# Pipelined four-layer graph network stack with attention and weighted output

A Trainium2 kernel in raw Bass, and a series of changes to it. Each change is traced through the code, then its result is given.

The kernel processes graphs in groups of `G = 4`, and each round works on up to five groups at once, at the stages named next, front, mid, late and tail. Every engine has its own `body(r)` and instruction stream: sync moves data, PE forms products and transposes in the eight banks of `ps`, and the scalar, vector and GpSimd engines copy, normalise and combine the results. Most large products are made of three passes over high and low parts, with the pass that needs the late low part issued last. The streams are ordered by the semaphores in `S`, most of which rise by `G` per round. `Round._value` turns a stage and an offset into the awaited count, drops the wait for counts of zero or less, and caps it at `total` while the pipeline drains.

## The inputs

The reference program's inputs, by name, type and shape:

~~~text
x: float32 [128, 128, 256]
adj: float32 [128, 128, 128]
L0_gnn_W1: float32 [512, 256]
L0_gnn_b1: float32 [512]
L0_gnn_gamma: float32 [512]
L0_gnn_beta: float32 [512]
L0_gnn_W2: float32 [256, 512]
L0_gnn_b2: float32 [256]
L1_gnn_W: float32 [256, 256]
L1_gnn_a: float32 [512, 1]
L2_gnn_Wv: float32 [256, 256]
L2_gnn_bv: float32 [256]
L2_gnn_aw: float32 [512, 1]
L2_gnn_ab: float32 [1]
L2_gnn_Wk: float32 [3, 256, 256]
L2_gnn_bk: float32 [3, 256]
L3_gnn_W_qk: float32 [128, 256]
L3_gnn_W_v: float32 [256, 256]
~~~

## The kernel

This version passes the check below. Parts that the changes do not touch are left out, as marked.

~~~python
from contextlib import ExitStack
import concourse.bass as bass
from concourse import mybir
F32 = mybir.dt.float32
F32R = mybir.dt.float32r
ALU = mybir.AluOpType
ACT = mybir.ActivationFunctionType
AX_X = mybir.AxisListType.X
EPS_LN = 1e-5
EPS_SUM = 1e-12
SLOPE = 0.2
NEG_INF = -9.0e15
TINY = 1.2e-38
EMPTY = 1e-30
P = 128
class Round:
    def __init__(self, i, groups, G, steady=False):
        self.i, self.G, self.total, self.steady = i, G, groups * G, steady
        def has(n):
            return steady or 0 <= n < groups
        self.has_next, self.has_front, self.has_mid = has(i + 1), has(i), has(i - 1)
        self.has_late, self.has_tail = has(i - 2), has(i - 3)
    def _value(self, n, k):
        v = n * self.G + k
        if self.steady:
            return v
        return None if v <= 0 else min(v, self.total)
    def next(self, k):
        return self._value(self.i + 1, k)
    def front(self, k):
        return self._value(self.i, k)
    def mid(self, k):
        return self._value(self.i - 1, k)
    def late(self, k):
        return self._value(self.i - 2, k)
    def tail(self, k):
        return self._value(self.i - 3, k)
    def loads(self, n):
        return (n + 1) * 16
def wait(eng, sem, value):
    if value is not None:
        eng.wait_ge(sem, value)
def gnn_stack(nc, x, adjT, w1T, w2T, cols, rows, l1_w, l2_wv, l2_wk, wvT, wqkT, out):
    N, C, D = x.shape
    DH = w1T.shape[1]
    KC = D // P
    HC = DH // P
    G = 4
    GROUPS = N // G
    PAIRS = G // 2
    FIRST_STEADY = 4
    ATT = wqkT.shape[1] // 2
    assert C == P and G * C == 512 and GROUPS > FIRST_STEADY + 1
    K2, K1, K0, KALL = 0, D + 2, 2 * D + 2, 3 * D + 2
    R = {}
# ... lines 56 to 60 left out
    ROWS = at
    with ExitStack() as ctx:
        def sb(name, *shape):
            return ctx.enter_context(nc.sbuf_tensor(name, [P, *shape], F32))
        def split(name, *shape):
            return [ctx.enter_context(nc.sbuf_tensor(f"{name}_{part}", [P, *shape], F32R)) for part in ("hi", "lo")]
        def sem(name):
            return ctx.enter_context(nc.semaphore(name))
        ps = ctx.enter_context(nc.psum_tensor("ps", [P, 8, 512], F32))
# ... lines 70 to 165 left out
        s_ready s_copied deg_a deg_b deg_ready rd_spread gt_ready nm0 nmr_ready filled res0_ready
        yT_ready yT_copied yT_lo u_ready hT_ready hT_hi hT_lo sq_step sq_half sq_done hs_half hs_done hsums_ready zr_ready hst_ready hm_a hvar_ready vare_h rsh_ready z_ready
        c2_ready x1_ready st1 ag1 h1_ready var1 rs1_ready
        h1T_ready h1T_copied h1T_lo wh_ready wh12_ready b1_spread q_ready lz lr_ready pT_ready rz_ready whs_ready
        att_ready el_ready ea_ready x2_ready
        st2 ag2 h2_ready var2 rs2_ready h2T_ready h2T_copied h2T_lo p2_ready p2_copied sij_ready sjc_a sjc_ready b2_spread zb_ready zb5_ready eb_ready al_ready
        p1_ready p1_copied ap_ready rsum_a rsum_ready z1_ready p0_ready p0_copied p0b_ready az_ready vb_ready relu_ready x3_ready x3_moved
        st3 ag3 h3_ready var3 rs3_ready h3T_ready h3T_copied h3T_lo vqk_ready vqk_copied ak_ready qak_ready w_ready
        wT_ready wmax_ready wex_ready wz_ready wn_ready wback_ready wcol_ready vw_ready x4_ready
        """.split()
        S = {n: sem(n) for n in names}
# ... lines 177 to 187 left out
        def group(t, n):
            if isinstance(n, int):
                return t[n * G:(n + 1) * G].rearrange("g p d -> p g d")
            return t[bass.ds(n * G, G)].rearrange("g p d -> p g d")
        @block.sync
        def _(sp):
            def chunked(w):
                return w.rearrange("(c p) n -> p c n", p=P)
            def spread_row(name):
                a, n = R[name]
                return rows[:, a:a + n].broadcast_to((P, n))
# ... lines 199 to 208 left out
            def body(r):
                if r.has_next:
                    if r.steady or r.i >= 0:
# ... lines 212 to 216 left out
                        sp.dma_start(x_in[:], group(x, r.i + 1)).then_inc(S["x_loaded"], 16)
                if r.has_tail:
                    wait(sp, S["x4_ready"], r.tail(G))
                    sp.dma_start(group(out, r.i - 3), x4[:]).then_inc(S["stored"], 16)
                if r.has_mid:
                    wait(sp, S["al_ready"], r.mid(G))
                    wait(sp, S["ak_ready"], r.late(G))
# ... lines 224 to 230 left out
        def _(pe):
            def product(dst, lhsT, rhs, chunks):
                for c in range(chunks):
                    last = pe.matmul(dst, lhsT(c), rhs(c), start=(c == 0), stop=(c == chunks - 1))
                return last
            def split_product(dst, lhsT, rhs, chunks, late, *lo_ready):
                high_passes(dst, lhsT, rhs, chunks, late)
                for sem_, value in lo_ready:
                    wait(pe, sem_, value)
                return low_pass(dst, lhsT, rhs, chunks, late)
            def high_passes(dst, lhsT, rhs, chunks, late):
                for a, b in ((0, 0), (late, 1 - late)):
                    for c in range(chunks):
                        pe.matmul(dst, lhsT(a, c), rhs(b, c), start=(a == b == c == 0), stop=False)
            def low_pass(dst, lhsT, rhs, chunks, late):
                for c in range(chunks):
                    last = pe.matmul(dst, lhsT(1 - late, c), rhs(late, c), start=False, stop=(c == chunks - 1))
                return last
# ... lines 249 to 261 left out
            def spread(dst, col):
                return pe.transpose(dst, col.broadcast_to((P, P)), ident[:])
            def next_d(r):
                pe.wait_ge(S["deg_ready"], r.next(G))
                wait(pe, S["vb_ready"], r.mid(2))
                for g in range(G):
                    last = spread(ps[:, 0, g * C:(g + 1) * C], deg[:, 2, g:g + 1])
                last.then_inc(S["rd_spread"], G)
            def next_y(r, c):
                wait(pe, S["vb_ready"], r.mid(G))
                if c == 0:
                    wait(pe, S["q_ready"], r.front(G))
                else:
                    wait(pe, S["vqk_copied"], r.late(3))
                pe.wait_ge(S["gt_ready"], r.next(G))
                for g in range(G):
                    pe.wait_ge(S["h0_ready"], r.next(g + 1))
                    last = product(ps[:, 1 + c, g * C:(g + 1) * C], lambda k: h0[:, g, c * P:(c + 1) * P],
                                   lambda k: gt[:, g, :], 1)
                last.then_inc(S["yT_ready"], 2)
            U_BANKS = (5, 6, 7, 1)
            def front_w1(r, hc):
                pe.wait_ge(S["yT_copied"], r.front(G))
                if hc < 3:
                    wait(pe, S["whs_ready"], r.mid(hc + 2))
                else:
                    wait(pe, S["yT_lo"], r.front(2))
                split_product(ps[:, U_BANKS[hc], :], lambda a, c: w1s[a][:, c, hc * P:(hc + 1) * P],
                              lambda b, c: yTs[b][:, c, :], KC,
                              1, (S["yT_lo"], r.front(G))).then_inc(S["u_ready"], 1)
            def late_h3(r, b):
                wait(pe, S["p1_copied"], r.mid(2 * b + 2))
                if b == 0:
                    wait(pe, S["hT_ready"], r.front(G))
                transposes(S["h3_ready"], r.late, (1, 2), S["h3T_ready"], b)
            def mid_h2(r, b):
                pe.wait_ge(S["x2_ready"], r.mid(2 * b + 2))
                transposes(S["h2_ready"], r.mid, (0, 4), S["h2T_ready"], b)
            def front_h1(r, b):
                wait(pe, S["vqk_copied"], r.late(b + 1))
                wait(pe, S["hT_hi"], r.front(b + 2))
                transposes(S["h1_ready"], r.front, (6, 7), S["h1T_ready"], b)
            def transposes(h_ready, value, banks, ready, b):
                for g in (2 * b, 2 * b + 1):
                    pe.wait_ge(h_ready, value(g + 1))
                    for c in range(KC):
                        last = pe.transpose(ps[:, banks[b], ((g % 2) * KC + c) * P:((g % 2) * KC + c + 1) * P],
                                            h[:, g, c * P:(c + 1) * P], ident[:])
                    last.then_inc(ready, 1)
            def mid_p2(r, g):
                pe.wait_ge(S["h2T_copied"], r.mid(2 * (g // 2) + 2))
                if g == 0:
                    pe.wait_ge(S["h2T_lo"], r.mid(G))
                else:
                    wait(pe, S["hT_hi"], r.front(g))
                split_product(ps[:, 4 + g, 0:D + 2], lambda a, c: h2Ts[a][:, g, c, :],
                              lambda b, c: wl2s[b][:, c, K2:K2 + D + 2], KC,
                              0, (S["h2T_lo"], r.mid(2 * (g // 2) + 2))).then_inc(S["p2_ready"], 1)
            def mid_p1(r, g):
                if g < 2:
                    wait(pe, S["hT_ready"], r.front(G))
                else:
                    wait(pe, S["wcol_ready"], r.tail(G))
                pe.wait_ge(S["h2T_copied"], r.mid(2 * (g // 2) + 2))
                split_product(ps[:, 1 + g // 2, (g % 2) * D:(g % 2 + 1) * D], lambda a, c: h2Ts[a][:, g, c, :],
                              lambda b, c: wl2s[b][:, c, K1:K1 + D], KC,
                              0, (S["h2T_lo"], r.mid(2 * (g // 2) + 2))).then_inc(S["p1_ready"], 1)
            def mid_b2(r):
                pe.wait_ge(S["sij_ready"], r.mid(G))
                pe.wait_ge(S["p2_copied"], r.mid(1))
                for g in range(G):
                    last = spread(ps[:, 4, g * C:(g + 1) * C], sij[:, g, 1:2])
                last.then_inc(S["b2_spread"], G)
            Z_BANKS = (3, 5)
            def front_w2(r, g):
                b = g // 2
                if b == 0:
                    wait(pe, S["wex_ready"], r.tail(G))
                else:
                    wait(pe, S["p2_copied"], r.mid(2))
                pe.wait_ge(S["hT_hi"], r.front(G))
                split_product(ps[:, Z_BANKS[b], (g % 2) * D:(g % 2 + 1) * D],
                              lambda a, c: hTs[a][:, c, g * C:(g + 1) * C], lambda b, c: w2s[b][:, c, :], HC,
                              0, (S["hT_lo"], r.front(G))).then_inc(S["zr_ready"], 1)
            def front_sums(r, g):
                pe.wait_ge(S["hs_done"], r.front(G))
                pe.wait_ge(S["sq_done"], r.front(G))
                if g == 0:
                    wait(pe, S["h2T_lo"], r.mid(2))
                for k, t in enumerate((hs, sq)):
                    last = product(ps[:, 0, 2 * g + k:2 * g + k + 1], lambda c: t[:, 0, g * C:(g + 1) * C],
                                   lambda c: ones[:, 0:1], 1)
                last.then_inc(S["hsums_ready"], 1)
            def mid_ap(r, g):
                pe.wait_ge(S["al_ready"], r.mid(G))
                pe.wait_ge(S["p2_copied"], r.mid(g + 1))
                wait(pe, *((S["hvar_ready"], r.front(G)), (S["h3T_lo"], r.late(2)), (S["h3T_lo"], r.late(G)),
                           (S["z_ready"], r.front(2)))[g])
                if not r.has_late and 0 < g < 3:
                    wait(pe, S["p1_copied"], r.mid(2 * g))
                product(ps[:, g, 0:D + 1], lambda c: alT[:, g, :], lambda c: p2[:, g, :],
                        1).then_inc(S["ap_ready"], 1)
            VQK_BANKS = (6, 7, 2, 3)
            def late_vqk(r, g):
                if not r.has_mid and g == 2:
                    pe.wait_ge(S["h3T_lo"], r.late(G))
                pe.wait_ge(S["h3T_copied"], r.late(2 * (g // 2) + 2))
                wait(pe, *((S["p2_copied"], r.mid(3)), (S["p2_copied"], r.mid(G)), (S["p0_copied"], r.mid(2)),
                           (S["p0_copied"], r.mid(G)))[g])
                split_product(ps[:, VQK_BANKS[g], 0:D + 2 * ATT], lambda a, c: h3Ts[a][:, g, c, :],
                              lambda b, c: wl3s[b][:, c, :], KC,
                              0, (S["h3T_lo"], r.late(2 * (g // 2) + 2))).then_inc(S["vqk_ready"], 1)
            def front_c2(r, g):
                pe.wait_ge(S["z_ready"], r.front(2 * (g // 2) + 2))
                if g < 2:
                    wait(pe, S["zb_ready"], r.mid(G))
                product(ps[:, 4 + g // 2, (g % 2) * D:(g % 2 + 1) * D], lambda c: gt[:, g, :],
                        lambda c: z[:, g, :], 1).then_inc(S["c2_ready"], 1)
            def mid_az(r, g):
                pe.wait_ge(S["z1_ready"], r.mid(g + 1))
                product(ps[:, g // 2, (g % 2) * D:(g % 2 + 1) * D], lambda c: alT[:, g, :],
                        lambda c: p1[:, g, :], 1).then_inc(S["az_ready"], 1)
            def mid_p0(r, g):
                pe.wait_ge(S["z1_ready"], r.mid(3 + g // 2))
                split_product(ps[:, 2 + g // 2, (g % 2) * D:(g % 2 + 1) * D], lambda a, c: h2Ts[a][:, g, c, :],
                              lambda b, c: wl2s[b][:, c, K0:K0 + D], KC,
                              0, (S["h2T_lo"], r.mid(G))).then_inc(S["p0_ready"], 1)
            def front_wh(r, b):
                free = ((S["deg_ready"], r.next(G)), (S["deg_ready"], r.next(G)), (S["h1T_lo"], r.front(2)),
                        (S["h1T_lo"], r.front(G)))
                pe.wait_ge(S["h1T_copied"], r.front(2 * b + 2))
                parts = [(ps[:, 4 + g, 0:D + 2], lambda a, c, g=g: h1Ts[a][:, g, c, :],
                          lambda b, c: wl1s[b][:, c, :], KC, 0) for g in (2 * b, 2 * b + 1)]
# ... lines 395 to 414 left out
                    wait(pe, S["gt_ready"], r.next(G))
                    wait(pe, S["vb_ready"], r.mid(2))
                product(ps[:, 4 * (g // 2), (g % 2) * D:(g % 2 + 1) * D], lambda c: pT[:, g, :],
                        lambda c: wh[:, g, :], 1).then_inc(S["att_ready"], 1)
            def late_ak(r):
                pe.wait_ge(S["vqk_copied"], r.late(G))
                pe.wait_ge(S["adj_l_loaded"], r.loads(r.i - 2))
                for g in range(G):
                    last = product(ps[:, 3, g * ATT:(g + 1) * ATT], lambda c: adj_l[:, g, :],
                                   lambda c: vqk[:, g, D + ATT:D + 2 * ATT], 1)
                last.then_inc(S["ak_ready"], G)
            def late_turn(r):
                pe.wait_ge(S["w_ready"], r.late(G))
                pe.transpose(ps[0:G, 3, 256:256 + C], wrow[:], ident[:]).then_inc(S["wT_ready"], G)
            def tail_turn(r):
                pe.wait_ge(S["wn_ready"], r.tail(G))
                wait(pe, S["yT_lo"], r.front(G))
                pe.transpose(ps[:, 2, 0:G], wex[0:G, :], ident[0:G, 0:G]).then_inc(S["wback_ready"], G)
            def body(r):
                if r.has_front:
                    front_w1(r, 0)
                    front_w1(r, 1)
                    front_w1(r, 2)
                    front_w1(r, 3)
                if r.has_mid:
                    mid_h2(r, 0)
                    mid_h2(r, 1)
                if not r.steady and r.i == 0:
                    pe.wait_ge(S["set_dve"], 1)
                    pe.wait_ge(S["set_pool"], 1)
                if r.has_front:
                    front_w2(r, 0)
                    front_w2(r, 1)
                if r.has_tail:
                    tail_turn(r)
                if r.has_mid:
                    mid_p2(r, 0)
                    mid_p2(r, 1)
                    mid_p2(r, 2)
                    mid_p2(r, 3)
                    mid_p1(r, 0)
                    mid_p1(r, 1)
                if r.has_front:
                    front_sums(r, 0)
                    front_sums(r, 1)
                if r.has_mid:
                    mid_b2(r)
                    mid_p1(r, 2)
                if r.has_front:
                    front_sums(r, 2)
                    front_sums(r, 3)
                if r.has_mid:
                    mid_p1(r, 3)
                if r.has_late:
                    late_h3(r, 0)
                if r.has_front:
                    front_w2(r, 2)
                if r.has_late:
                    late_h3(r, 1)
                if r.has_front:
                    front_w2(r, 3)
                if r.has_late:
                    late_vqk(r, 0)
                if r.has_mid:
                    mid_ap(r, 0)
                    mid_ap(r, 1)
                    mid_ap(r, 2)
                    mid_ap(r, 3)
                if r.has_late:
                    late_vqk(r, 1)
                if r.has_front:
# ... lines 486 to 488 left out
                    front_c2(r, 3)
                if r.has_mid:
                    mid_az(r, 0)
                    mid_az(r, 1)
# ... lines 493 to 496 left out
                if r.has_next:
                    next_s(r, 0)
                    next_s(r, 1)
                if r.has_mid:
                    mid_p0(r, 2)
                if r.has_front:
                    front_h1(r, 0)
                    front_h1(r, 1)
                if r.has_mid:
                    mid_p0(r, 3)
                if r.has_front:
# ... lines 508 to 511 left out
                if r.has_front:
                    front_b1(r)
                if r.has_late:
                    late_vqk(r, 2)
                    late_vqk(r, 3)
                if r.has_next:
                    next_y(r, 0)
                    next_y(r, 1)
                if r.has_late:
                    late_ak(r)
                if r.has_front:
# ... lines 523 to 525 left out
                    front_att(r, 3)
                if r.has_late:
                    late_turn(r)
            pe.wait_ge(S["consts_made"], 4)
            rounds(pe, body, setup)
        @block.scalar
        def _(act):
            def scaled(dst, src, scale):
                return act.activation(dst, src, ACT.Copy, scale=scale)
            def copy_vqk(r, g, b):
                act.wait_ge(S["rs3_ready"], r.late(G))
                act.wait_ge(S["vqk_ready"], r.late(g + 1))
                scaled(vqk[:, g, :], ps[:, b, 0:D + 2 * ATT], rs[:, 3, g:g + 1]).then_inc(S["vqk_copied"], 1)
            def square(r, k):
                act.wait_ge(S["hT_ready"], r.front(2 * k + 2))
                act.activation(sq[:, 2 * k:2 * k + 2, :], hT[:, 2 * k:2 * k + 2, :],
                               ACT.Square).then_inc(S["sq_step"], G // 2)
            U_BANKS = (5, 6, 7, 1)
            def copy_u(r, hc):
                act.wait_ge(S["u_ready"], r.front(hc + 1))
                kinds = [(hT, "hT_ready"), (hTs[0], "hT_hi")]
                for dst, ready in kinds[::-1] if hc == HC - 1 else kinds:
                    act.activation(dst[:, hc, :], ps[:, U_BANKS[hc], :], ACT.Relu,
                                   bias=cols_sb[:, 0, hc:hc + 1]).then_inc(S[ready], 1)
            def tail_exp(r):
                act.wait_ge(S["wmax_ready"], r.tail(G))
                act.activation(wex[0:G, :], ps[0:G, 3, 256:256 + C], ACT.Exp, bias=wsm[0:G, 0:1],
                               accum_out=wsm[0:G, 1:2]).then_inc(S["wex_ready"], G)
            def copy_h2T(r, b):
                act.wait_ge(S["h2T_ready"], r.mid(2 * b + 2))
                act.activation(h2Ts[0][:, 2 * b:2 * b + 2], ps[:, 4 * b, :], ACT.Relu).then_inc(S["h2T_copied"], 2)
            def copy_h1T(r, b):
                act.wait_ge(S["h1T_ready"], r.front(2 * b + 2))
                act.activation(h1Ts[0][:, 2 * b:2 * b + 2], ps[:, 6 + b, :], ACT.Relu).then_inc(S["h1T_copied"], 2)
            def weigh(r, b):
                act.wait_ge(S["wcol_ready"], r.tail(G))
                if r.steady or r.i > 3:
                    act.wait_ge(S["stored"], r.loads(r.i - 4))
                for g in (2 * b, 2 * b + 1):
                    scaled(x4[:, g, :], vqk[:, g, 0:D], wcol[:, g:g + 1]).then_inc(S["vw_ready"], 1)
            def copy_p2(r, g):
                act.wait_ge(S["sij_ready"], r.mid(G))
                scaled(p2[:, g, 0:D], ps[:, 4 + g, 0:D], rs[:, 2, g:g + 1]).then_inc(S["p2_copied"], 1)
# ... lines 569 to 577 left out
            def keep_x3(r):
                wait(act, S["x4_ready"], r.tail(G))
                act.wait_ge(S["x3_ready"], r.late(G))
                act.activation(x3[:], x3n[:], ACT.Copy).then_inc(S["x3_moved"], G)
            def norm_x(r, b):
                act.wait_ge(S["nmr_ready"], r.next(G))
                wait(act, S["res0_ready"], r.front(G))
                for g in (2 * b, 2 * b + 1):
                    act.activation(h0[:, g, :], x_in[:, g, :], ACT.Relu, bias=nmr[:, 1, g:g + 1],
                                   scale=rs[:, 0, g:g + 1]).then_inc(S["h0_ready"], 1)
            def copy_s(r, b):
                act.wait_ge(S["s_ready"], r.next(2 * b + 2))
                act.activation(s_sb[:, 2 * b:2 * b + 2, :],
                               ps[:, 4 + b, 0:2 * (C + 1)].rearrange("p (g c) -> p g c", g=2)[:, :, 0:C],
                               ACT.Copy).then_inc(S["s_copied"], 2)
            def relu_p0(r):
                act.wait_ge(S["vb_ready"], r.mid(G))
                act.activation(p0[:], p0[:], ACT.Relu).then_inc(S["relu_ready"], G)
            def softmax(r, b):
                act.wait_ge(S["lr_ready"], r.front(2 * b + 2))
                for g in (2 * b, 2 * b + 1):
                    act.activation(pT[:, g, :], pT[:, g, :], ACT.Exp, bias=qmax[:, g:g + 1],
                                   accum_out=zsum[:, g:g + 1]).then_inc(S["pT_ready"], 1)
            def elu_exp(r, b):
                act.wait_ge(S["ea_ready"], r.front(2 * b + 2))
                act.activation(ps[:, 4 * b, :], ps[:, 4 * b, :], ACT.Exp).then_inc(S["el_ready"], 2)
            def copy_h3T(r, b):
                act.wait_ge(S["h3T_ready"], r.late(2 * b + 2))
                act.activation(h3Ts[0][:, 2 * b:2 * b + 2], ps[:, 1 + b, :], ACT.Relu).then_inc(S["h3T_copied"], 2)
            def copy_yT(r, c):
                act.wait_ge(S["yT_ready"], r.next(2 * c + 2))
                act.activation(yTs[0][:, c, :], ps[:, 1 + c, :], ACT.Copy).then_inc(S["yT_copied"], 2)
            def copy_p1(r, b):
                act.wait_ge(S["rs2_ready"], r.mid(G))
                act.wait_ge(S["p1_ready"], r.mid(2 * b + 2))
                for g in (2 * b, 2 * b + 1):
                    scaled(p1[:, g, :], ps[:, 1 + b, (g % 2) * D:(g % 2 + 1) * D],
                           rs[:, 2, g:g + 1]).then_inc(S["p1_copied"], 1)
            def copy_p0(r, b):
                wait(act, S["x3_ready"], r.late(G))
                act.wait_ge(S["p0_ready"], r.mid(2 * b + 2))
                for g in (2 * b, 2 * b + 1):
                    scaled(p0[:, g, :], ps[:, 2 + b, (g % 2) * D:(g % 2 + 1) * D],
                           rs[:, 2, g:g + 1]).then_inc(S["p0_copied"], 1)
            def body(r):
                if r.has_front:
                    copy_u(r, 0)
                if r.has_tail:
                    tail_exp(r)
                if r.has_front:
                    copy_u(r, 1)
                    copy_u(r, 2)
                    copy_u(r, 3)
                if r.has_mid:
                    copy_h2T(r, 0)
                    copy_h2T(r, 1)
                if not r.steady and r.i == 0:
                    act.wait_ge(S["set_dve"], 1)
                if r.has_front:
                    square(r, 0)
                    square(r, 1)
                if r.has_tail:
                    weigh(r, 0)
                    weigh(r, 1)
                if r.has_mid:
                    copy_p2(r, 0)
                    copy_p2(r, 1)
# ... lines 645 to 649 left out
                    copy_p1(r, 1)
                if r.has_late:
                    copy_h3T(r, 0)
                    copy_h3T(r, 1)
                    keep_x3(r)
                if r.has_next:
                    norm_x(r, 0)
                    norm_x(r, 1)
                if r.has_late:
                    copy_vqk(r, 0, 6)
                    copy_vqk(r, 1, 7)
                if r.has_mid:
                    copy_p0(r, 0)
                if r.has_next:
                    copy_s(r, 0)
                    copy_s(r, 1)
                if r.has_front:
                    copy_h1T(r, 0)
                    copy_h1T(r, 1)
                if r.has_mid:
                    copy_p0(r, 1)
                    relu_p0(r)
                if r.has_late:
                    copy_vqk(r, 2, 2)
                if r.has_front:
                    softmax(r, 0)
                if r.has_late:
                    copy_vqk(r, 3, 3)
                if r.has_front:
# ... lines 679 to 697 left out
        def _(pool):
            def rsqrt(layer, src, ready, value, mid, done):
                pool.wait_ge(ready, value)
                pool.tensor_scalar(var_e[:, layer, :], src, 0.0, EPS_LN, ALU.max, ALU.add).then_inc(mid, G)
                pool.wait_ge(mid, value)
                pool.tensor_tensor(rs[:, layer, :], var_e[:, layer, :], neg_half[:], ALU.pow).then_inc(done, G)
            def front_lo(r, hc):
                pool.wait_ge(S["hT_hi"], r.front(hc + 1))
                pool.wait_ge(S["hT_ready"], r.front(hc + 1))
                pool.tensor_tensor(hTs[1][:, hc, :], hT[:, hc, :], hTs[0][:, hc, :],
                                   ALU.subtract).then_inc(S["hT_lo"], 1)
            def add_squares(r, k):
                pool.wait_ge(S["sq_step"], r.front(2 * k + 2))
                pool.tensor_tensor(sq[:, 2 * k, :], sq[:, 2 * k, :], sq[:, 2 * k + 1, :],
                                   ALU.add).then_inc(S["sq_half"], G // 2)
            def join_squares(r):
                pool.wait_ge(S["sq_half"], r.front(G))
                pool.tensor_tensor(sq[:, 0, :], sq[:, 0, :], sq[:, 2, :], ALU.add).then_inc(S["sq_done"], G)
            def add_h(r, k):
                pool.wait_ge(S["hT_ready"], r.front(3 + k))
                pool.tensor_tensor(hs[:, k, :], hT[:, k, :], hT[:, 2 + k, :], ALU.add).then_inc(S["hs_half"], G // 2)
            def join_h(r):
                pool.wait_ge(S["hs_half"], r.front(G))
                pool.tensor_tensor(hs[:, 0, :], hs[:, 0, :], hs[:, 1, :], ALU.add).then_inc(S["hs_done"], G)
            def add_x4(r, b):
                s = slice(2 * b, 2 * b + 2)
                pool.wait_ge(S["vw_ready"], r.tail(2 * b + 2))
                pool.tensor_tensor(x4[:, s], x4[:, s], x3[:, s], ALU.add).then_inc(S["x4_ready"], 2)
            def shift_x(r):
# ... lines 727 to 731 left out
            def mask_edges(r):
                pool.wait_ge(S["adj_m_loaded"], r.loads(r.i - 1))
                pool.wait_ge(S["zb_ready"], r.mid(G))
                pool.tensor_tensor(alT[:], zb[:], adj_m[:], ALU.mult).then_inc(S["al_ready"], G)
            def add_xb(r, b):
                s = slice(2 * b, 2 * b + 2)
                pool.wait_ge(S["x_loaded"], r.loads(r.i + 1))
                pool.tensor_tensor(xb[:, s], x_in[:, s], b2m1[:].rearrange("p (a d) -> p a d", a=1)
                                   .broadcast_to((P, 2, D)), ALU.add).then_inc(S["xb_ready"], 2)
# ... lines 741 to 746 left out
            def add_res0(r, b):
                s = slice(2 * b, 2 * b + 2)
                pool.wait_ge(S["h0_ready"], r.next(2 * b + 2))
                pool.wait_ge(S["xb_ready"], r.next(2 * b + 2))
                pool.tensor_tensor(res0[:, s], xb[:, s], h0[:, s], ALU.add).then_inc(S["res0_ready"], 2)
# ... lines 752 to 770 left out
                def low(hi, lo, raw, n):
                    pool.wait_ge(S["weights_hi"], n)
                    pool.tensor_tensor(lo, raw, hi, ALU.subtract).then_inc(S["weights_lo"], 1)
# ... lines 774 to 782 left out
            def body(r):
                if r.has_front:
# ... lines 785 to 787 left out
                    front_lo(r, 3)
                if r.has_mid:
                    rsqrt(2, mv[:, 2, :, 1], S["ag2"], r.mid(G), S["var2"], S["rs2_ready"])
                if r.has_front:
                    add_h(r, 0)
# ... lines 793 to 796 left out
                    join_squares(r)
                if r.has_late:
                    rsqrt(3, mv[:, 3, :, 1], S["ag3"], r.late(G), S["var3"], S["rs3_ready"])
                if r.has_front:
                    rsqrt(4, hmean[:, 1, :], S["hvar_ready"], r.front(G), S["vare_h"], S["rsh_ready"])
                if r.has_mid:
                    mask_edges(r)
                if r.has_next:
                    rsqrt(0, mv[:, 0, :, 1], S["ag0"], r.next(G), S["var0"], S["rs0_ready"])
                    shift_x(r)
                if r.has_tail:
                    add_x4(r, 0)
                    add_x4(r, 1)
                if r.has_next:
                    add_xb(r, 0)
                    add_xb(r, 1)
                if r.has_mid:
                    add_bias(r, 0)
                if r.has_front:
                    rsqrt(1, mv[:, 1, :, 1], S["ag1"], r.front(G), S["var1"], S["rs1_ready"])
                if r.has_mid:
                    add_bias(r, 1)
                    add_x3(r, 0)
# ... lines 820 to 826 left out
        def _(dve):
            def low(parts, where, src):
                return dve.tensor_tensor(parts[1][where], src, parts[0][where], ALU.subtract)
            def low_of_relu(parts, where, src):
                return dve.scalar_tensor_tensor(parts[1][where], src, 0.0, parts[0][where].bitcast(F32), ALU.max,
                                                ALU.subtract)
            def y_low(copied, c):
                dve.wait_ge(S["yT_copied"], copied)
                low(yTs, (slice(None), c), ps[:, 1 + c, :]).then_inc(S["yT_lo"], 2)
            def setup():
# ... lines 837 to 845 left out
                def row(name):
                    a, n = R[name]
                    return raw_rows[:, a:a + n]
# ... lines 849 to 853 left out
                def dot(dst, a, b):
                    dve.tensor_tensor_reduce(scrap, a, b, 1.0, 0.0, ALU.mult, ALU.add, dst).then_inc(S["folded"], 1)
                    step[0] += 1
                    dve.wait_ge(S["folded"], step[0])
# ... lines 858 to 887 left out
                dve.wait_ge(S["set_pool"], 1)
            def moments(layer, src, value, st, ag, before=None, tail=None):
                for g in range(G + 2):
                    if 1 <= g <= G:
# ... lines 892 to 896 left out
                    elif g == G:
                        (tail or fill)(G - 2)
                    if 1 <= g <= G:
                        dve.bn_aggr(mv[:, layer, g - 1, :], stats[:, layer, g - 1, :]).then_inc(ag, 1)
                    if tail and 2 <= g < G:
                        tail(g - 2)
                    elif tail and g > G:
                        tail(G - 1)
            def fill(g):
                dve.memset(c0[:, 0:1], 0.0).then_inc(S["filled"], 1)
            def centred(layer, src, dst, value, st, ag, done, before=None):
                def tail(g):
                    dve.wait_ge(ag, value(g + 1))
                    dve.tensor_scalar(dst[:, g, :], src[:, g, :], mv[:, layer, g, 0:1], None, ALU.subtract, ALU.add,
                                      accum_out=unread[:, layer, g:g + 1]).then_inc(done, 1)
                moments(layer, src, value, st, ag, before, tail)
            def next_count(r):
                dve.wait_ge(S["adj_f_loaded"], r.loads(r.i + 1))
# ... lines 915 to 918 left out
            def next_inverse(r):
                dve.wait_ge(S["counted"], r.next(G))
                dve.reciprocal(cnt[:, 1, :], cnt[:, 0, :]).then_inc(S["inv_b"], G)
# ... lines 922 to 927 left out
            def next_moments(r):
                dve.wait_ge(S["x_loaded"], r.loads(r.i + 1))
                moments(0, x_in, r.next, S["st0"], S["ag0"])
            def next_penalty(r):
                dve.wait_ge(S["adj_f_loaded"], r.loads(r.i + 1))
                dve.tensor_scalar(pen[:], adj_f[:], 0.5, NEG_INF, ALU.is_le, ALU.mult).then_inc(S["pen_ready"], G)
            def degrees():
                return ps[:, 4:6, 0:2 * (C + 1)].rearrange("p b (g c) -> p b g c", g=2)[:, :, :, C]
            def degree_bounds(r):
                dve.wait_ge(S["s_copied"], r.next(G))
                dve.tensor_scalar(deg[:, 0, :].rearrange("p (b g) -> p b g", b=2), degrees(), TINY, None,
                                  ALU.max).then_inc(S["deg_a"], G)
            def degree_inverse(r):
                dve.wait_ge(S["deg_a"], r.next(G))
                dve.reciprocal(deg[:, 1, :], deg[:, 0, :]).then_inc(S["deg_b"], G)
# ... lines 943 to 963 left out
            def mid_columns(r):
                dve.wait_ge(S["rs2_ready"], r.mid(G))
                dve.wait_ge(S["p2_ready"], r.mid(G))
                dve.tensor_tensor(sij[:], ps[:, 4:8, D:D + 2], rs[:, 2, :].rearrange("p (g a) -> p g a", a=1)
# ... lines 968 to 984 left out
            def mid_z1(r, g):
                dve.wait_ge(S["rsum_ready"], r.mid(G))
                dve.wait_ge(S["p1_copied"], r.mid(g + 1))
                dve.scalar_tensor_tensor(p1[:, g, :], ps[:, g, 0:D], rsum[:, 1, g:g + 1], p1[:, g, :], ALU.mult,
                                         ALU.add).then_inc(S["z1_ready"], 1)
# ... lines 990 to 1033 left out
            def front_max(r, b):
                s = slice(2 * b, 2 * b + 2)
                dve.wait_ge(S["lz"], r.front(2 * b + 2))
                dve.tensor_reduce(qmax[:, s], pT[:, s, :], AX_X, ALU.max, negate=True).then_inc(S["lr_ready"], 2)
# ... lines 1038 to 1042 left out
            def front_inverse(r, b):
                s = slice(2 * b, 2 * b + 2)
                dve.wait_ge(S["pT_ready"], r.front(2 * b + 2))
                dve.reciprocal(rz[:, s], zsum[:, s]).then_inc(S["rz_ready"], 2)
# ... lines 1047 to 1051 left out
            def late_weights(r):
                dve.wait_ge(S["ak_ready"], r.late(G))
                dve.tensor_tensor(qak[:], ps[:, 3, 0:G * ATT].rearrange("p (g d) -> p g d", g=G),
                                  vqk[:, :, D:D + ATT], ALU.mult).then_inc(S["qak_ready"], G)
            def late_sum(r):
                dve.wait_ge(S["qak_ready"], r.late(G))
                dve.tensor_reduce(wrow[:], qak[:], AX_X, ALU.add).then_inc(S["w_ready"], G)
            def tail_max(r):
                dve.wait_ge(S["wT_ready"], r.tail(G))
                dve.tensor_reduce(wsm[0:G, 0:1], ps[0:G, 3, 256:256 + C], AX_X, ALU.max,
                                  negate=True).then_inc(S["wmax_ready"], G)
            def tail_out(r):
                dve.wait_ge(S["wback_ready"], r.tail(G))
                dve.tensor_copy(wcol[:], ps[:, 2, 0:G]).then_inc(S["wcol_ready"], G)
            SPLIT_PAIR = "p (g c n) -> p g c n"
            def pair(b):
                return slice(None), slice(2 * b, 2 * b + 2)
            def mid_low(r, b):
                dve.wait_ge(S["h2T_copied"], r.mid(2 * b + 2))
                low_of_relu(h2Ts, pair(b), ps[:, 4 * b, :].rearrange(SPLIT_PAIR, c=KC, g=2)).then_inc(S["h2T_lo"], 2)
            def front_low(r, b):
                dve.wait_ge(S["h1T_copied"], r.front(2 * b + 2))
                low_of_relu(h1Ts, pair(b), ps[:, 6 + b, :].rearrange(SPLIT_PAIR, c=KC, g=2)).then_inc(S["h1T_lo"], 2)
            def tail_norm(r):
                dve.wait_ge(S["wex_ready"], r.tail(G))
                dve.reciprocal(wsm[0:G, 2:3], wsm[0:G, 1:2]).then_inc(S["wz_ready"], G)
                dve.wait_ge(S["wz_ready"], r.tail(G))
                dve.tensor_scalar(wex[0:G, :], wex[0:G, :], wsm[0:G, 2:3], None, ALU.mult, ALU.add,
                                  accum_out=wsm[0:G, 3:4]).then_inc(S["wn_ready"], G)
            def mid_ln2(r):
                dve.wait_ge(S["x2_ready"], r.mid(G))
                dve.wait_ge(S["h1T_ready"], r.mid(G))
                centred(2, x2, h, r.mid, S["st2"], S["ag2"], S["h2_ready"])
            def late_ln3(r):
                dve.wait_ge(S["x3_ready"], r.late(G))
                wait(dve, S["h2T_ready"], r.mid(G))
                centred(3, x3n, h, r.late, S["st3"], S["ag3"], S["h3_ready"])
            def late_low(r, b):
                dve.wait_ge(S["h3T_copied"], r.late(2 * b + 2))
                low_of_relu(h3Ts, pair(b), ps[:, 1 + b, :].rearrange(SPLIT_PAIR, c=KC, g=2)).then_inc(S["h3T_lo"], 2)
            def body(r):
                if r.has_mid:
                    elu_low(r, 0)
                if r.has_front and (r.steady or r.i > 0):
                    y_low(r.front(G), 1)
                if r.has_mid:
                    elu_low(r, 1)
                if r.has_tail:
                    tail_max(r)
                if r.has_mid:
                    elu_high(r, 0)
                    elu_high(r, 1)
                    mid_ln2(r)
                if r.has_tail:
                    tail_norm(r)
                if r.has_mid:
                    mid_low(r, 0)
                    mid_low(r, 1)
                if r.has_tail:
                    tail_out(r)
                if r.has_next:
                    next_moments(r)
                if r.has_mid:
                    mid_columns(r)
                if r.has_late:
                    late_ln3(r)
                if r.has_mid:
                    mid_edges(r)
                if r.has_front:
                    front_variance(r)
                if r.has_late:
                    late_low(r, 0)
                if r.has_front:
                    front_z(r, 0)
                if r.has_late:
                    late_low(r, 1)
                if r.has_next:
# ... lines 1129 to 1131 left out
                if r.has_front:
                    front_z(r, 1)
                if r.has_mid:
                    z1_scale(r)
                    mid_z1(r, 0)
# ... lines 1137 to 1148 left out
                if r.has_front:
                    front_low(r, 1)
                if r.has_mid:
                    mid_vb(r, 0)
                    mid_vb(r, 1)
# ... lines 1154 to 1179 left out
def kernel(**inputs):
# ... lines 1181 to 1185 left out
    def column(v):
        return v.reshape(-1, P).T
# ... lines 1188 to 1203 left out
    for name, v in laid_out.items():
        v = _np.ascontiguousarray(v)
        arrays[f"in_{name}"] = v
        args.append(nc.dram_tensor(f"in_{name}", v.shape, _mybir.dt.from_np(v.dtype), kind="ExternalInput").ap())
    args.append(nc.dram_tensor("out_x", a["x"].shape, _mybir.dt.float32, kind="ExternalOutput").ap())
# ... lines 1209 to 1212 left out
~~~

## The check

Each version is built for the chip and then run in the instruction-level simulator with its race detector on. The run must end, and the outputs must be finite and agree with the reference within bounds. A version can fail by a data race (a PSUM bank conflict among them), a semaphore race, a deadlock, NaN or inf, wrong values, a read of memory that it has not written, or a refusal by the build. The simulator fills memory that was never written with NaN and refuses most reads of bytes that still belong to an earlier tile.

## Change 1, to the kernel above

~~~diff
--- before.py
+++ after.py
@@ -292,7 +292,7 @@
             def late_h3(r, b):
                 wait(pe, S["p1_copied"], r.mid(2 * b + 2))
                 if b == 0:
-                    wait(pe, S["hT_ready"], r.front(G))
+                    wait(pe, S["hT_hi"], r.front(G))
                 transposes(S["h3_ready"], r.late, (1, 2), S["h3T_ready"], b)
             def mid_h2(r, b):
                 pe.wait_ge(S["x2_ready"], r.mid(2 * b + 2))
@@ -608,7 +608,6 @@
                 act.wait_ge(S["yT_ready"], r.next(2 * c + 2))
                 act.activation(yTs[0][:, c, :], ps[:, 1 + c, :], ACT.Copy).then_inc(S["yT_copied"], 2)
             def copy_p1(r, b):
-                act.wait_ge(S["rs2_ready"], r.mid(G))
                 act.wait_ge(S["p1_ready"], r.mid(2 * b + 2))
                 for g in (2 * b, 2 * b + 1):
                     scaled(p1[:, g, :], ps[:, 1 + b, (g % 2) * D:(g % 2 + 1) * D],
~~~

The change makes `late_h3` wait on `hT_hi` instead of `hT_ready` and drops the `rs2_ready` wait from `copy_p1`. Two things are to be checked: whether both of `copy_u`'s reads of bank 1 are complete before `late_h3(r, 0)` writes that bank, and whether an earlier wait on the scalar engine already orders `copy_p1`'s read of `rs[:, 2, :]` after `rsqrt` writes it.

`copy_u(r, 3)` reads bank 1 twice. For `hc == HC - 1` it takes `kinds[::-1]`, so the first read fills `hTs[0]` and raises `hT_hi`, and the second fills `hT` and raises `hT_ready`. The new wait alone covers only the first read. Earlier in the same PE `body`, however, `mid_p1(r, 0)` waits for `hT_ready` at `r.front(G)`, which the second read raises. PE passes that before it comes to `late_h3(r, 0)`. `has_late` without `has_mid` means i = groups + 1, where `has_front` is false too; the last `copy_u` ran in round groups − 1, and `mid_p1(r, 0)` of round groups already waited for `hT_ready` at `total`. Both reads precede the write in every round.

`rsqrt` writes `rs[:, 2, :]` and raises `rs2_ready`. `mid_columns` waits for it at `r.mid(G)` before it computes `sij`, and `copy_p2` waits for `sij_ready` at `r.mid(G)`. The scalar `body` is printed in full up to `copy_p2(r, 0)`, and every `copy_p1` comes after it. The read of `rs` stays ordered.

Verdict: it passes the check.

Result: the version passed the check.

## Change 2, on top of change 1

~~~diff
--- before.py
+++ after.py
@@ -319,7 +319,7 @@
                               0, (S["h2T_lo"], r.mid(2 * (g // 2) + 2))).then_inc(S["p2_ready"], 1)
             def mid_p1(r, g):
                 if g < 2:
-                    wait(pe, S["hT_ready"], r.front(G))
+                    wait(pe, S["hT_hi"], r.front(G))
                 else:
                     wait(pe, S["wcol_ready"], r.tail(G))
                 pe.wait_ge(S["h2T_copied"], r.mid(2 * (g // 2) + 2))
@@ -608,6 +608,7 @@
                 act.wait_ge(S["yT_ready"], r.next(2 * c + 2))
                 act.activation(yTs[0][:, c, :], ps[:, 1 + c, :], ACT.Copy).then_inc(S["yT_copied"], 2)
             def copy_p1(r, b):
+                act.wait_ge(S["rs2_ready"], r.mid(G))
                 act.wait_ge(S["p1_ready"], r.mid(2 * b + 2))
                 for g in (2 * b, 2 * b + 1):
                     scaled(p1[:, g, :], ps[:, 1 + b, (g % 2) * D:(g % 2 + 1) * D],
~~~

The change makes `mid_p1` wait on `hT_hi` instead of `hT_ready` for its first two products and restores the `rs2_ready` wait in `copy_p1`. Two things are to be checked: whether `mid_p1`'s `h2T_copied` wait places its bank 1 write after `copy_u`'s last read into `hT`, and whether `late_h3(r, 0)` still follows that read in every round, including those without `has_mid`.

`mid_p1(r, 0)` and `mid_p1(r, 1)` write bank 1 after `h2T_copied` reaches `r.mid(2)`. `copy_h2T(r, 0)` raises that count, and the scalar `body` issues it after `copy_u(r, 3)`; the Trainium skill's PSUM page calls that engine's queue strict FIFO. A semaphore chain gives the same order. `front_w2(r, 0)`, earlier on PE, waits for `hT_lo` at `r.front(G)` before its low pass. `front_lo(r, 3)` makes the fourth increment only after `hT_ready` reaches `r.front(4)`, which is the second read of bank 1. The write comes after both reads, though `hT_hi` marks only the first.

With `has_mid`, `late_h3(r, 0)` follows `mid_p1(r, 0)` on PE and inherits this order. `has_late` without `has_mid` means i = groups + 1. The last `copy_u` ran in round groups − 1, and that round's `front_w2(r, 0)` had already held PE for `hT_lo` at `total`.

The restored `rs2_ready` wait closes no circle: `copy_p2` has already waited for `sij_ready`, which `mid_columns` computes after `rs2_ready`.

Verdict: it passes the check.

Result: the version passed the check.

## Change 3, on top of change 2

~~~diff
--- before.py
+++ after.py
@@ -363,8 +363,6 @@
                         1).then_inc(S["ap_ready"], 1)
             VQK_BANKS = (6, 7, 2, 3)
             def late_vqk(r, g):
-                if not r.has_mid and g == 2:
-                    pe.wait_ge(S["h3T_lo"], r.late(G))
                 pe.wait_ge(S["h3T_copied"], r.late(2 * (g // 2) + 2))
                 wait(pe, *((S["p2_copied"], r.mid(3)), (S["p2_copied"], r.mid(G)), (S["p0_copied"], r.mid(2)),
                            (S["p0_copied"], r.mid(G)))[g])
@@ -608,7 +606,6 @@
                 act.wait_ge(S["yT_ready"], r.next(2 * c + 2))
                 act.activation(yTs[0][:, c, :], ps[:, 1 + c, :], ACT.Copy).then_inc(S["yT_copied"], 2)
             def copy_p1(r, b):
-                act.wait_ge(S["rs2_ready"], r.mid(G))
                 act.wait_ge(S["p1_ready"], r.mid(2 * b + 2))
                 for g in (2 * b, 2 * b + 1):
                     scaled(p1[:, g, :], ps[:, 1 + b, (g % 2) * D:(g % 2 + 1) * D],
~~~

The change drops `late_vqk`'s `h3T_lo` wait for rounds without `has_mid` and the `rs2_ready` wait in `copy_p1`. Two things are to be checked: whether `late_low(r, 1)` has finished reading bank 2 before `late_vqk(r, 2)` starts its high passes there in the draining round, and whether `copy_p1`'s read of `rs[:, 2, :]` is ordered after `rsqrt` through `sij_ready`.

`late_low(r, 1)` on the vector engine reads `ps[:, 1 + b, :]` with b = 1, all of bank 2, once `h3T_copied` reaches `r.late(4)`. `late_vqk(r, 2)` writes bank 2, from `VQK_BANKS = (6, 7, 2, 3)`, after the same `h3T_copied` count and `p0_copied` at `r.mid(2)`. With `has_mid`, `mid_ap(r, 2)` stands between and waits for `h3T_lo` at `r.late(G)`. In the draining round i = groups + 1 it is not issued, and `r.mid(2)` is capped at `total`, which round groups supplies.

PE's earlier `late_vqk(r, 0)` and `late_vqk(r, 1)` wait for `h3T_lo` only at `r.late(2)`, which `late_low(r, 0)` raises. Inside `late_vqk(r, 2)`, `split_product` issues `high_passes` first and waits for `h3T_lo` at `r.late(4)` only before `low_pass`. So `copy_h3T(r, 1)` releases PE's first write and the vector read of bank 2 together.

The `rs[:, 2, :]` read holds: `copy_p2` waits for `sij_ready`, computed after `rs2_ready`. Bank 2 has a write and a read with no order, a collision on the chip as well.

Verdict: it fails with a data race.

Result: the version failed with a data race.

~~~text
PsumBankConflict: PSUM bank conflict (core 0): DVE READ(ps) and the earlier PE WRITE(ps) both use PSUM bank 2, partitions 0-31, and nothing orders them: the earlier instruction is PE instruction #8634 and engine DVE is only synchronized with PE instructions through #8618. Two engines may not access one 2048-byte PSUM bank within the same 32-partition quadrant at the same time, reads included and whether or not their bytes overlap (here partitions 0-127 on PE and 0-127 on DVE): the bank is one single-ported RAM per partition and the hardware does not arbitrate. On trn2 the NEFF runs to completion and NRT reports TRAINIUM_NC_ERROR_TYPE_PSUM_COLLISION (NRT_EXEC_COMPLETED_WITH_ERR, code 1004), a colliding read can return corrupted data and a colliding Activation or DVE write is mostly dropped; measured for every pairing of a PE write, an Activation read or write and a DVE read or write in one block, clean across quadrants and across banks. Order the two with a semaphore wait, or put them on different banks. (neuron-cc's scheduler fences such pairs, in a pass concourse does not run; Tile serializes the accesses to each PSUM bank.)
[cut]
~~~
